# A change to a kernel

A Trainium2 kernel in raw Bass. Each change is traced through the code before it is run; then its result is given, and at the end why.

## The inputs

From the reference program:

~~~python
kernel_name = 'mk_seq_preln_d1_jaxref_r8_9dc5e4'
~~~

The reference program's inputs, by name, type and shape:

~~~text
L0_attn_x: float32 [4, 1024, 128]
L0_attn_Wq: float32 [1024, 128]
L0_attn_Wk: float32 [1024, 128]
L0_attn_Wv: float32 [1024, 128]
L0_attn_Wo: float32 [128, 1024]
L0_attn_bo: float32 [128]
L0_ffn_w_gate: float32 [352, 128]
L0_ffn_w_up: float32 [352, 128]
L0_ffn_w_down: float32 [128, 352]
~~~

## The kernel

This version passes the check below. Parts that the changes do not touch are left out, as marked.

~~~python
import math
from contextlib import ExitStack
import concourse.bass as bass
from concourse import mybir
F32 = mybir.dt.float32
F32R = mybir.dt.float32r
BF16 = mybir.dt.bfloat16
F16 = mybir.dt.float16
U32 = mybir.dt.uint32
ALU = mybir.AluOpType
ACT = mybir.ActivationFunctionType
AX = mybir.AxisListType
P = 128
B, N, DIM = 4, 1024, 128
HEADS, DH = 16, 64
FF = 352
PAIRS = HEADS // 2
NPAIR = B * PAIRS
TILES = B * N // P
TB = N // P
HALF = N // 2
JT = N // P
IT = HALF // P
# ... lines 24 to 36 left out
MB, X0, X1 = range(3)
JOBS = [("m", MB, (0, 0), (0, 1), (0, 0)), ("k0", X0, (0, 1), (0, 2), (0, 2)), ("k1", MB, (0, 2), (0, 3), (0, 3)),
        ("q0", MB, (0, 4), (0, 5), (0, 5)), ("q1", X0, (0, 5), (0, 6), (0, 6)),
        ("m", MB, (1, 0), (1, 1), (1, 0)), ("t0", X1, (1, 1), (1, 2), None), ("x", MB, (1, 3), (1, 4), None),
        ("o0", X0, (1, 5), None, (1, 6)), ("t1", X1, (1, 5), (1, 6), None), ("h0", MB, (1, 6), (1, 7), None),
        ("m", MB, (2, 0), (2, 1), (2, 0)), ("g0", X0, (2, 1), (2, 2), (2, 2)), ("h1", X1, (2, 1), (2, 2), None),
        ("w0", X1, (2, 1), (2, 2), None), ("w2", X1, (2, 1), (2, 2), None), ("u0", X1, (2, 2), None, (2, 3)),
# ... lines 44 to 50 stand in the diff
AT_H_BEGIN, AT_H = ((3, 6),), ((0, 2), (0, 3), (0, 6), (1, 2), (1, 3))
AT_LN_STATS, AT_LN_MEAN, AT_LN = ((1, 2), (1, 6)), (1, 7), ((1, 2), (1, 4), (2, 0), (2, 2))
AT_W = ((1, 2), (1, 2), (1, 4), (1, 6), (1, 6), (1, 6))
AT_W2 = ((2, 2), (2, 2), (2, 4), (2, 6), (2, 6), (2, 6))
# ... lines 55 to 60 stand in the diff
VALUES = {1: ((0, 0),), 2: ((0, 1),), 3: ((0, 2),), 4: ((1, 0),), 5: ((0, 3),), 6: ((1, 1),), 7: ((1, 2), (1, 3))}
W_TURNS = ((1, 0), (0, 0), (2, 0), (2, 1), (1, 1), (0, 1))
def wait(eng, sem, n):
    if isinstance(n, int) and n <= 0:
        return
    eng.wait_ge(sem, n)
def flags(r):
    return 2 <= r <= NPAIR + 1, 1 <= r <= NPAIR, r < NPAIR
# ... lines 69 to 77 stand in the diff
        return prev
    if name in "xgu":
        return ffn_two(r, 1) is not None
    if name in "hd":
        return ffn_two(r, 2) is not None
    if name == "n":
        return 2 <= r <= 2 * (B - 1) and r % 2 == 0
# ... lines 85 to 102 stand in the diff
def job_ahead(r, k, s, bank):
    for back in range(2):
        places = [(JOBS[m][ON_PE], m) for m in range(len(JOBS)) if r >= back and JOBS[m][1] == bank and runs(r - back, m)
                  and (back or JOBS[m][ON_PE] < (k, s))]
        if places:
            place, m = max(places)
            return m, back, (r - back, *place)
    return None
def maxima_ahead(r, k, s):
    for back in range(r + 1):
        for a in reversed(range(8)):
            at = (a // 2, 4 * (a % 2))
            if (back or at <= (k, s)) and has_max(r - back, at[0]):
                return 4 * (4 * (r - back - 1) + at[0] + 2) + 2 * (a % 2), (r - back, *at)
    return None
def jobs_at(engine, r, k, s):
    return [n for n, job in enumerate(JOBS) if job[engine] == (k, s) and runs(r, n)]
def build(nc, x, wq, wk, wv, wo, bo, w_gate, w_up, w_down, out):
    with ExitStack() as ctx:
# ... lines 122 to 127 left out
        ident = sb("ident", [P, P])
        x2 = sb("x2", [P, B, TB, DIM])
        xT = [sb(f"xT_{part}", [P, B, N], F16) for part in ("high", "low")]
# ... lines 131 to 133 left out
        half = sb("minus_half", [P, TB])
# ... lines 135 to 144 left out
        q_parts = [sb(f"q_{part}", [P, N], F16) for part in ("high", "low")]
        k_parts = [sb(f"k_{part}", [P, N], F16) for part in ("high", "low")]
        w_scale = sb("w_scale", [P, 3, PAIRS])
        qk_scale = sb("qk_scale", [P, PAIRS])
        head_top = sb("head_top", [PAIRS, 2])
        head_diag = sb("head_diag", [PAIRS, 2, PAIRS])
        ones_8 = sb("ones_8", [PAIRS, P])
        exp_scale = sb("exp_scale", [P, 2, PAIRS])
        k_inv = sb("k_inv", [P, PAIRS])
        k_scale = sb("k_scale", [P, PAIRS])
        lift = sb("lift", [P, 1])
        w_inv = sb("w_inv", [P, 3, PAIRS])
        wT = [sb(f"wT_{part}", [P, 3, PAIRS, P], F16) for part in ("high", "low")]
        wo_s = sb("wo_s", [P, PAIRS, DIM])
# ... lines 159 to 162 left out
        negm = [sb(f"negm{n}", [P, IT]) for n in range(2)]
        m_high = [sb(f"m_high{n}", [IT, P], F16) for n in range(2)]
        m_low = [sb(f"m_low{n}", [IT, P], F16) for n in range(2)]
        den = sb("den", [P, 2, IT])
        rden = sb("rden", [P, 2, IT])
        o_raw = [sb(f"o_raw{n}", [P, IT, VC]) for n in range(2)]
        o_n = [sb(f"o_n{n}", [P, TB, 2 * DH]) for n in range(2)]
# ... lines 170 to 201 left out
        s_dqh = [sem(f"q_high_placed{h}") for h in range(2)]
        s_dql = [sem(f"q_low_placed{h}") for h in range(2)]
        s_dkh = [sem(f"k_high_placed{h}") for h in range(2)]
# ... lines 205 to 216 left out
        s_pv = sem("pv_done")
        s_on = sem("o_normalised")
        s_dn = sem("sums_made")
        s_nr = sem("norm_step")
        s_ot = sem("oT_made")
        s_x2 = sem("x2_added")
        s_bo = sem("bias_added")
        mb_ready = [sem(f"mb_ready{n}") for n in range(3)]
        s_out = sem("out_written")
        w_banks = [st[0], st[1], st[0], st[1], ob, mb[MB]]
# ... lines 227 to 234 stand in the diff
            if name[0] in "qk":
                return s_lo, 4 * g + (0 if name[0] == "k" else 2) + c + 1
# ... lines 237 to 245 stand in the diff
                return ffn.s_we, c + 1
            if name[0] in "xd":
                return ffn.taken[name[0]], ffn_two(g, 1 if name == "x" else 2) + 1
            if name[0] in ffn.taken:
                return ffn.taken[name[0]], 2 * ffn_two(g, 2 if name[0] == "h" else 1) + c + 1
            return s_mr, 4 * (g - 1) + unit + 2
        x_t = x.rearrange("b (t p) d -> p b t d", p=P)
        out_t = out.rearrange("b (t p) d -> p (b t) d", p=P)
        block = ctx.enter_context(nc.Block())
        def rounds(eng, body):
            def alone(r):
                body(r, r, (r + 1) % 2)
            for r in range(NPAIR + 2):
                alone(r)
        @block.sync
        def _(sp):
            sp.dma_start(x2[:, 0, :, :], x_t[:, 0, :, :]).then_inc(s_x[0], 16)
            for m, w in ((1, wk), (0, wq), (2, wv)):
                sp.dma_start(w_raw[:, m, :, :], w.rearrange("(a p) d -> p a d", p=P)).then_inc(s_wl[m], 16)
            sp.dma_start(bo_b[:, :], bo.partition_broadcast(P)).then_inc(s_c, 16)
            sp.dma_start(wo_s[:, :, :], wo.rearrange("a p d -> p a d")).then_inc(s_wl[3], 16)
            for b in range(1, B):
                sp.dma_start(x2[:, b, :, :], x_t[:, b, :, :]).then_inc(s_x[b], 16)
            ffn.load(sp, w_gate, w_up, w_down)
# ... lines 270 to 276 stand in the diff
                        sp.dma_start(q_hm[n][part:part + 1, half * HALF:(half + 1) * HALF]
                                     .rearrange("a (t i) -> a t i", t=IT), rows[u][:, :]).then_inc(s_md[u], 16)
                if r == 0:
                    sp.wait_ge(s_qz, 4)
                if cur:
                    place_max(0)
                if nxt:
                    n = 2 * (1 - q)
                    wait(sp, s_hi, 4 * g + 2)
                    for h in range(2):
                        high = k_parts[0][h * DH:(h + 1) * DH, :]
                        sp.dma_start(k_hh[n + h][0:DH, :], high).then_inc(s_dkh[h], 16)
                        sp.dma_start(k_hh[n + h][DH:P, :], high).then_inc(s_dkh[h], 16)
# ... lines 290 to 294 left out
                if nxt:
                    wait(sp, s_hi, 4 * g + 4)
                    for h in range(2):
                        high = q_parts[0][h * DH:(h + 1) * DH, :]
                        sp.dma_start(q_hl[n + h][0:DH, :], high).then_inc(s_dqh[h], 16)
                        if r:
                            sp.dma_start(q_hm[n + h][DH:P, :], high).then_inc(s_dqh[h], 16)
# ... lines 302 to 306 left out
                if ffn_two(r, 2) is not None:
                    ffn.store(sp, out_t, s_out, x2, ffn_two(r, 2))
# ... lines 309 to 311 left out
            ffn.sync(sp, out_t, s_out, x2)
        @block.gpsimd
        def _(pool):
            pool.memset(half[:, :], -0.5).then_inc(s_hf, 1)
            pool.memset(minus[:, :], -1.0).then_inc(s_hf, 1)
            pool.memset(eps[:, :], LN_EPS).then_inc(s_hf, 1)
            pool.memset(ident[:, :], 0.0).then_inc(s_id, 1)
            pool.wait_ge(s_id, 1)
            pool.affine_select(out=ident[:, :], in_=ident[:, :], compare_op=ALU.not_equal, fill=1.0,
# ... lines 321 to 325 left out
            ffn.constants(pool)
            pool.wait_ge(s_hf, 3)
            def root(b):
# ... lines 329 to 331 left out
                pool.tensor_tensor(rstd[:, :], var_eps[:, :], half[:, :], ALU.pow).then_inc(s_rs, 1)
# ... lines 333 to 335 left out
            def bias(b):
                pool.wait_ge(s_xn, 4 * (b + 1))
                pool.tensor_tensor(x2[:, b, :, :], x2[:, b, :, :],
# ... lines 339 to 349 left out
            pool.tensor_tensor(wo_s[:, :, :], wo_s[:, :, :], w_scale[:, 2, :].unsqueeze(2).to_broadcast([P, PAIRS, DIM]),
# ... lines 351 to 356 left out
            def round_(g, r, q):
                prev, cur, nxt = flags(r)
                for k in range(4):
                    for s in range(SLOTS):
# ... lines 361 to 363 left out
                        if ffn_two(r, 0) is not None and (k, s) == AT_ROOT:
                            ffn.root(pool, ffn_two(r, 0))
# ... lines 366 to 373 left out
            ffn.gpsimd(pool)
        @block.tensor
        def _(pe):
            pe.wait_ge(s_id, 2)
            def turn_x(bank, b, c):
                pe.wait_ge(s_xn, 4 * b + 2 * c + 2)
                for t in range(4):
                    last = pe.transpose(bank[:, t * P:(t + 1) * P], xn[:, 4 * c + t, :], ident[:, :])
                return last
            def turn_w(m, h, bank):
                for a in range(4):
                    last = pe.transpose(bank[:, a * P:(a + 1) * P], w_raw[:, m, 4 * h + a, :], ident[:, :])
                last.then_inc(s_wt, 1)
            pe.wait_ge(s_ks, 1)
            pe.transpose(sm_banks[0][0:PAIRS, 0:P], qk_scale[:, :], ident[:, :]).then_inc(s_kt, 1)
            turn_x(mb[X0], 0, 0).then_inc(s_xt, 1)
            pe.wait_ge(s_kh, 1)
            turn_w(1, 0, st[0])
            turn_x(mb[MB], 0, 1).then_inc(s_xt, 1)
            pe.wait_ge(s_ks, 4)
            pe.matmul(sm_banks[0][:, P:P + 2 * PAIRS], ones_8[:, :], head_diag[:, :, :].rearrange("c h a -> c (h a)"),
# ... lines 395 to 397 left out
            def turn_rest():
# ... lines 399 to 405 left out
                turn_w(0, 1, mb[MB])
            def of_pair(w, m, g):
                return w[:, m, bass.ds(g % PAIRS, 1), :].rearrange("p a n -> p (a n)")
            def of_batch(x, g, at, n):
                return x[:, bass.ds(g // PAIRS, 1), at:at + n].rearrange("p a n -> p (a n)")
            def job(name, g, r, q, n):
                bank = mb[JOBS[n][1]]
                c = int(name[1:] or 0)
                before = job_before(r, n)
                maxima = maxima_ahead(r, *JOBS[n][ON_PE]) if JOBS[n][1] != MB else None
                if maxima is not None and (before is None or maxima[1] > (r - before[1], *JOBS[before[0]][ON_PE])):
                    wait(pe, s_mx, maxima[0] + 1)
                elif before is not None:
# ... lines 419 to 421 left out
                if r == 0 and name[0] in "kq":
                    pe.wait_ge(s_xe, c + 1)
                    pe.wait_ge(s_we, 1 + "kq".index(name[0]))
                if name[0] in "qk":
                    for w, a in ((0, 0), (0, 1), (1, 0)):
                        last = pe.matmul(bank[:, :], of_pair(wT[w], "qk".index(name[0]), g), of_batch(xT[a], g, c * HALF, HALF),
                                         start=(w == 0 and a == 0), stop=(w == 1))
                elif name[0] == "v":
                    for t in range(4):
                        for a, w in ((0, 0), (0, 1), (1, 0)):
# ... lines 432 to 445 stand in the diff
                elif name[0] == "w":
                    last = ffn.turn_weights(pe, bank, c, ident)
                elif name[0] in "xguhd":
                    last = ffn.job(pe, name[0], c, bank, ffn_two(r, 2 if name[0] in "hd" else 1), ident)
                else:
                    unit = JOBS[n][ON_PE][0]
                    wait(pe, s_mx, 4 * (4 * (g - 1) + unit + 2))
                    last = pe.transpose(bank[0:IT, 0:P], negm[(unit + 1) % 2][:, :], ident[:, :])
                last.then_inc(mb_ready[JOBS[n][1]], 1)
            def round_(g, r, q):
                prev, cur, nxt = flags(r)
                if r == 1:
                    pe.wait_ge(s_init, 4)
# ... lines 459 to 472 stand in the diff
                            if last is not None and (earlier is None or last[2] >= earlier[1]):
                                wait(pe, *taken(last[0], g - last[1]))
                        for a in range(2):
                            pair = 4 * (unit + 2) + 2 * d + a
                            wait(pe, s_mx, pair - 1)
                            t = half * IT + 2 * d + a
                            for h, q_rows in enumerate((q_hl[n], q_hm[n])):
# ... lines 480 to 483 left out
                    for s in range(SLOTS):
# ... lines 485 to 487 left out
                        if cur:
                            n = 2 * q + head
                            if s == 0:
                                wait(pe, s_md[k % 2], 32 * (2 * (g - 1) + k // 2 + 1))
                                if half == 0:
                                    wait(pe, s_dkl[head], 16 * g)
                                    wait(pe, s_dql[head], 16 * g)
                            wait(pe, s_ex, 32 * (g - 1) + slot - 1)
                            pe.matmul(st[s % 2][:, :], k_hh[n][:, s * P:(s + 1) * P],
                                      q_hl[n][:, half * HALF:(half + 1) * HALF], start=True, stop=False)
                            pe.matmul(st[s % 2][:, :], k_l1[n][:, s * P:(s + 1) * P],
# ... lines 499 to 505 stand in the diff
                                    wait(pe, s_ex, 8 * unit)
                                    if k == 1:
                                        wait(pe, s_v, 2 * g)
                                if (low, t) == (1, 0):
                                    wait(pe, s_lp, JT * unit)
                                o = t * VC
                                for j in range(JT):
                                    v_j = v[pq][:, j, ph, :]
# ... lines 514 to 523 left out
                            if s == SLOTS - 1:
                                last.then_inc(s_pv, 1)
                        for n in jobs_at(ON_PE, r, k, s):
                            job(JOBS[n][0], g, r, q, n)
# ... lines 528 to 531 left out
                if r == W_QUANT[2][0]:
                    pe.wait_ge(ffn.s_we, 3)
            rounds(pe, round_)
            ffn.tensor(pe, ident)
        @block.scalar
        def _(act):
# ... lines 538 to 545 left out
            for a in range(PAIRS):
                last = nc.scalar.activation(w_raw[:, 0, a, :], w_raw[:, 0, a, :], ACT.Copy, scale=w_inv[:, 0, a:a + 1])
            last.then_inc(s_ws[0], 1)
            act.wait_ge(s_xt, 1)
            high_x(0, 0, mb[X0])
            high_w(0)
            act.wait_ge(s_xt, 2)
            high_x(0, 1, mb[MB])
            high_w(1)
# ... lines 555 to 561 stand in the diff
                        wait(act, s_dqh[h], 32 * g)
                    nc.scalar.activation(q_parts[0][:, cols], bank[:, :], ACT.Copy).then_inc(s_hi, 1)
                elif name[0] == "k":
                    if g == 0:
                        act.wait_ge(s_ks, 8)
                    wait(act, mb_ready[JOBS[m][1]], ready)
                    for h in range(2 * (1 - c)):
                        wait(act, s_dkh[h], 32 * g)
                    nc.scalar.activation(k_parts[0][:, cols], bank[:, :], ACT.Copy,
                                         scale=k_scale[:, g % PAIRS:g % PAIRS + 1]).then_inc(s_hi, 1)
                elif name[0] == "t":
                    wait(act, mb_ready[JOBS[m][1]], ready)
                    nc.scalar.activation(oT[:, cols], bank[:, :], ACT.Copy).then_inc(s_ot, 1)
                elif name[0] == "v":
                    wait(act, mb_ready[JOBS[m][1]], ready)
                    nc.scalar.activation(v[1 - q][:, 4 * c:4 * c + 4, :, 2:2 + DH],
                                         bank[:, :].rearrange("p (t h d) -> p t h d", t=4, h=2), ACT.Copy).then_inc(s_vh, 1)
                elif name[0] == "n":
                    wait(act, mb_ready[JOBS[m][1]], ready)
                    high_x(r // 2, c, bank)
                elif name[0] == "w":
                    wait(act, mb_ready[JOBS[m][1]], ready)
                    ffn.take_weights(bank, c)
                elif name[0] in "xgh":
                    wait(act, mb_ready[JOBS[m][1]], ready)
                    ffn.take_scalar(name[0], c, bank)
                elif name[0] == "m":
                    wait(act, mb_ready[JOBS[m][1]], ready)
                    nc.scalar.activation(m_high[(JOBS[m][ON_PE][0] + 1) % 2][:, :], bank[0:IT, 0:P],
                                         ACT.Copy, scale=1.0 / MAX_UNIT).then_inc(s_mh, 1)
            def normed(b, c):
# ... lines 593 to 595 left out
                for t in range(2 * c, 2 * c + 2):
                    last = nc.scalar.activation(xn[:, t, :], x2[:, b, t, :], ACT.Identity, bias=nmr[:, t:t + 1],
                                                scale=rstd[:, t:t + 1])
                last.then_inc(s_xn, 1)
            def out_taken(g, q, k):
                at = output_of(g, q, k)[0]
                wait(act, s_pv, at + 1)
                nc.scalar.activation(o_raw[k % 2][:, :, :].rearrange("p t n -> p (t n)"), ob[:, 0:IT * VC], ACT.Copy
                                     ).then_inc(s_ob, 1)
            def round_(g, r, q):
                prev, cur, nxt = flags(r)
                for k in range(4):
                    unit = 4 * (g - 1) + k
                    for s in range(SLOTS):
                        if s == 0 and (prev if k < 2 else cur):
                            out_taken(g, q, k)
                        if 2 <= r <= 2 * (B - 1) and r % 2 == 0 and (k, s) in AT_LN:
                            normed(r // 2, AT_LN.index((k, s)))
                        ffn.beside_scalar(act, r, (k, s))
                        if ffn_two(r, 0) is not None and (k, s) == AT_NORM:
                            ffn.normed(act, x2, ffn_two(r, 0))
                        for n in jobs_at(ON_ACT, r, k, s):
                            take(JOBS[n][0], g, r, q, n)
                        if r == 0 and (k, s) == (1, 3):
                            wait(act, s_hi, 4)
                            for h in range(2):
                                act.dma_start(q_hm[h][DH:P, :], q_parts[0][h * DH:(h + 1) * DH, :]).then_inc(s_dqh[h], 16)
                        if r == 0 and (k, s) == (3, 3):
                            for n in range(2, 6):
                                high_w(n)
                        if cur:
# ... lines 627 to 633 stand in the diff
                            scaled(g, q, k, 2 * (s - 3))
            def scaled(g, q, k, first):
                at, pq, head, tile = output_of(g, q, k)
                wait(act, s_nr, at + 1)
                for t in range(first, first + 2):
                    last = nc.scalar.activation(o_n[pq][:, tile + t, head * DH:(head + 1) * DH], o_raw[k % 2][:, t, 1:VC],
                                                ACT.Copy, scale=rden[:, k % 2, t:t + 1])
                last.then_inc(s_on, 1)
            rounds(act, round_)
            ffn.scalar(act)
        @block.vector
        def _(dve):
            def ln_stats(b, c):
# ... lines 647 to 649 left out
                for t in range(4 * c, 4 * c + 4):
                    last = nc.vector.bn_stats(stats[:, t, :], x2[:, b, t, :])
# ... lines 652 to 658 left out
            def ln(b, c):
                if c == 0:
                    dve.wait_ge(s_rs, 2)
                for t in range(2 * c, 2 * c + 2):
                    last = nc.vector.tensor_scalar(xn[:, t, :], x2[:, b, t, :], mv[:, t, 0:1], rstd[:, t:t + 1],
# ... lines 664 to 695 left out
            def head_tops():
                dve.wait_ge(s_kt, 1)
                nc.vector.tensor_reduce(head_top[:, :], sm_banks[0][0:PAIRS, 0:P].rearrange("a (h d) -> a h d", h=2),
# ... lines 699 to 702 left out
                nc.vector.tensor_tensor(head_diag[:, :, :], ident[0:PAIRS, 0:PAIRS].unsqueeze(1).to_broadcast([PAIRS, 2, PAIRS]),
                                        head_top[:, :].unsqueeze(2).to_broadcast([PAIRS, 2, PAIRS]), ALU.mult).then_inc(s_ks, 1)
            def head_scales():
                dve.wait_ge(s_kt, 2)
                tops = sm_banks[0][:, P:P + 2 * PAIRS].rearrange("p (h a) -> p h a", h=2)
# ... lines 708 to 721 left out
            low_x(0, 0, mb[X0])
            low_w(0)
            head_scales()
            low_x(0, 1, mb[MB])
# ... lines 726 to 728 left out
            def take(name, g, r, q, m):
                bank, c = mb[JOBS[m][1]], int(name[1:] or 0)
# ... lines 731 to 737 left out
                elif name[0] == "k":
# ... lines 739 to 741 left out
                    nc.vector.scalar_tensor_tensor(out=k_parts[1][:, cols], in0=bank[:, :],
                                                   scalar=k_scale[:, g % PAIRS:g % PAIRS + 1], in1=k_parts[0][:, cols],
                                                   op0=ALU.mult, op1=ALU.subtract).then_inc(s_lo, 1)
                elif name[0] == "m":
                    u, number = (JOBS[m][ON_PE][0] + 1) % 2, 4 * (g - 1) + JOBS[m][ON_PE][0] + 2
                    wait(dve, s_mh, number)
                    nc.vector.scalar_tensor_tensor(out=m_low[u][:, :], in0=bank[0:IT, 0:P], scalar=1.0 / MAX_UNIT,
                                                   in1=m_high[u][:, :], op0=ALU.mult, op1=ALU.subtract).then_inc(s_mr, 1)
                elif name[0] == "v":
                    part = v[1 - q][:, 4 * c:4 * c + 4, :, :]
                    wait(dve, s_vh, 2 * g + c + 1)
                    nc.vector.tensor_tensor(part[:, :, :, 2 + DH:2 + 2 * DH], bank[:, :].rearrange("p (t h d) -> p t h d", t=4, h=2),
                                            part[:, :, :, 2:2 + DH], ALU.subtract).then_inc(s_v, 1)
# ... lines 755 to 768 stand in the diff
                wait(dve, s_ob, at + 1)
                nc.vector.tensor_scalar(den[:, k % 2, :], o_raw[k % 2][:, :, 0], EPS_LIFTED, None, ALU.add).then_inc(s_dn, 1)
                wait(dve, s_dn, at + 1)
                nc.vector.reciprocal(rden[:, k % 2, :], den[:, k % 2, :]).then_inc(s_nr, 1)
            def round_(g, r, q):
                prev, cur, nxt = flags(r)
                for k in range(4):
                    unit = 4 * (g - 1) + k
                    for s in range(SLOTS):
                        if has_max(r, k) and s % 4 < 2:
                            pair = 4 * (unit + 2) + 2 * (s // 4) + s % 4
                            wait(dve, s_sm, 2 * (pair + 1))
                            banks = sm[:, 2 * (1 - s % 4):2 * (1 - s % 4) + 2, :]
                            nc.vector.tensor_reduce(negm[k % 2][:, pair % 4:pair % 4 + 1], banks.rearrange("p a n -> p (a n)"),
# ... lines 783 to 785 left out
                        for n in jobs_at(ON_DVE, r, k, s):
                            take(JOBS[n][0], g, r, q, n)
# ... lines 788 to 790 left out
                        if 1 <= r < 2 * B - 1 and r % 2:
                            if (k, s) in AT_LN_STATS:
                                ln_stats((r + 1) // 2, AT_LN_STATS.index((k, s)))
                            if (k, s) == AT_LN_MEAN:
                                ln_mean((r + 1) // 2)
                        for n, (at, places) in enumerate(W_QUANT):
                            for part, place in enumerate(places):
# ... lines 798 to 812 stand in the diff
            ffn.vector(dve, x2)
ALL_BUT_LAST = -1
class Ffn:
    STEPS = 10
    LATE = (TILES - EARLY) // 2
    def __init__(self, nc, sb, sem, st, sm, ob, mb, probs, p_low, xn, ln_small, ln_consts):
        self.nc = nc
        self.gate, self.up, self.turn, self.down = st, sm, ob, mb
        self.wgu = sb("wgu", [P, 6, DIM])
        self.wd = sb("wd", [P, FF])
        self.wguT = sb("wguT", [P, 2, FF])
        self.wdT = sb("wdT", [P, 3, DIM])
        self.eps, self.half, self.minus = ln_consts
        self.spare = sb("spare", [P, 1])
        w = 2 * FF
        small = sb("q_small", [P, 3, 2 * FF // QB])
# ... lines 829 to 835 left out
        flat, at = xn[:, :, :].rearrange("p t d -> p (t d)"), FF
        self.th = flat[:, 0:FF]
        self.xq, self.xqT1 = flat[:, at:at + 2 * DIM], flat[:, at + 2 * DIM:at + 4 * DIM]
        flat = self.wgu[:, :, :].rearrange("p c d -> p (c d)")
        self.ha = flat[:, 0:FF]
        self.hq = sb("hidden", [P, 2 * FF])
        self.hT1 = sb("hiddenT", [P, 2, 3, P])
        nb = 2 * FF // QB
        small = self.wd[:, 0:4 * nb].rearrange("p (a n) -> p a n", a=4)
        flat = probs[0][:, :, :].rearrange("p a b -> p (a b)")
        self.big = [(small[:, 0, :], small[:, 2 + n, :], small[:, 1, :],
                     flat[:, n * 2 * FF:(n + 1) * 2 * FF], flat[:, 2 * N:2 * N + 2 * FF]) for n in range(2)]
        self.xqT = flat[:, 3 * N:4 * N]
        flat = probs[1][:, :, :].rearrange("p a b -> p (a b)")
        self.sg, self.ga, *self.h = (flat[:, n * 2 * FF:(n + 1) * 2 * FF].rearrange("p (t n) -> p t n", t=2)
# ... lines 851 to 854 left out
        self.g2 = flat[:, N:N + 2 * FF].rearrange("p (t n) -> p t n", t=2)
# ... lines 856 to 865 left out
        self.s_th = sem("tanh_made")
        self.s_ha = sem("gate_taken")
        self.s_hm = sem("hidden_made")
        self.s_hT = sem("hT1_made")
        self.s_fin = sem("tile_final")
        self.taken = {"x": self.s_xqT, "g": self.s_ha, "u": self.s_hm, "h": self.s_hT, "d": self.s_fin}
# ... lines 872 to 882 left out
    def load(self, sp, w_gate, w_up, w_down):
        sp.wait_ge(self.s_wz, 1)
        for n, w in enumerate((w_gate, w_up)):
            sp.dma_start(self.wgu[:, 3 * n:3 * n + 2, :], w[0:2 * P, :].rearrange("(c p) d -> p c d", p=P)
                         ).then_inc(self.s_wl, 16)
            sp.dma_start(self.wgu[0:FF - 2 * P, 3 * n + 2, :], w[2 * P:FF, :]).then_inc(self.s_wl, 16)
# ... lines 889 to 891 left out
    def quant(self, dve, scratch, data, width, at, part=None):
# ... lines 893 to 900 left out
        if part in (ALL_BUT_LAST, 0):
# ... lines 902 to 904 left out
        if part in (ALL_BUT_LAST, 1):
# ... lines 906 to 911 left out
        if part in (ALL_BUT_LAST, 2):
            dve.wait_ge(q, at + 5)
            nc.vector.tensor_scalar(w.bitcast(U32), v.bitcast(U32), EXPONENT, None, ALU.bitwise_and).then_inc(q, 1)
        if part == ALL_BUT_LAST:
# ... lines 916 to 921 left out
        if part == 3:
            dve.wait_ge(q, at + 7)
            nc.vector.scalar_tensor_tensor(out=v, in0=w, scalar=MAGIC_HALF, in1=v, op0=ALU.max, op1=ALU.add).then_inc(q, 1)
        if part == 4:
# ... lines 926 to 928 left out
        if part == 5:
            dve.wait_ge(q, at + 9)
            nc.vector.tensor_tensor(blocks(data), blocks(v), spread(scale), ALU.mult).then_inc(q, 1)
    def lift_steps(self, act, width, at):
        w = self.small[4][:, 0:width]
        act.wait_ge(self.s_q, at + 6)
        self.nc.scalar.activation(w, w, ACT.Copy, scale=MAGIC_HALF).then_inc(self.s_q, 1)
    def beside_scalar(self, act, r, here):
        for n, (at, places) in enumerate(W_QUANT):
            if r == at and here == AT_W_LIFT[places]:
                self.lift_steps(act, FF if n == 2 else 3 * DIM, self.STEPS * n)
        n = ffn_two(r, 0)
# ... lines 941 to 947 stand in the diff
            dve.wait_ge(self.s_wl, 16 * 5)
        if part == 0:
            wait(dve, self.s_q, self.STEPS * n)
        w = self.wd[:, :] if n == 2 else self.wgu[:, 3 * n:3 * n + 3, :].rearrange("p c d -> p (c d)")
        self.quant(dve, self.small, w, FF if n == 2 else 3 * DIM, self.STEPS * n, part)
    def turn_weights(self, pe, bank, n, ident):
        pe.wait_ge(self.s_q, self.STEPS * (n + 1))
        for c, (at, m) in enumerate(FFC):
            if n == 2:
                last = pe.transpose(bank[0:m, c * P:(c + 1) * P], self.wd[:, at:at + m], ident[:, :])
            else:
                last = pe.transpose(bank[:, at:at + m], self.wgu[0:m, 3 * n + c, :], ident[0:m, 0:m])
        return last
    def take_weights(self, bank, n):
        nc = self.nc
        if n == 2:
            for c, (at, m) in enumerate(FFC):
                last = nc.scalar.activation(self.wdT[0:m, c, :], bank[0:m, c * P:(c + 1) * P], ACT.Copy)
        else:
            last = nc.scalar.activation(self.wguT[:, n, :], bank[:, 0:FF], ACT.Copy)
        last.then_inc(self.s_we, 1)
    def two(self, x2, n):
        return x2[:, :, :, :].rearrange("p b t d -> p (b t) d")[:, 2 * n:2 * n + 2, :]
    def steps(self, n, hidden):
        return self.STEPS * (3 + hidden) + 2 * self.STEPS * n
    def beside_vector(self, dve, x2, r, here):
        nc = self.nc
        n = ffn_two(r, 1)
        if n is not None:
# ... lines 977 to 989 stand in the diff
        n = ffn_two(r, 0)
        if n is not None:
            x = self.two(x2, n)
            if here == AT_STATS:
                for t in range(2):
                    last = nc.vector.bn_stats(self.st1[:, t, :], x[:, t, :])
# ... lines 996 to 1001 left out
            for part, place in enumerate(AT_X):
                if here == place:
                    if part == 0:
                        dve.wait_ge(self.s_xn, n + 1)
                    self.quant(dve, self.small, self.xq[:, :], 2 * DIM, self.steps(n, False), part)
    def root(self, pool, n):
# ... lines 1008 to 1010 left out
        pool.tensor_tensor(self.rs1[:, :], self.ve1[:, :], self.half[:, 0:2], ALU.pow).then_inc(self.s_rt, 1)
# ... lines 1012 to 1014 left out
    def normed(self, act, x2, n):
        x = self.two(x2, n)
# ... lines 1017 to 1021 left out
    def job(self, pe, name, t, bank, n, ident):
        if name == "x":
            pe.wait_ge(self.s_q, self.steps(n, False) + self.STEPS)
            for t in range(2):
                last = pe.transpose(bank[:, t * P:(t + 1) * P], self.xq[:, t * DIM:(t + 1) * DIM], ident[:, :])
            return last
        if name in "gu":
            if name == "g":
                pe.wait_ge(self.s_xqT, n + 1)
            return pe.matmul(bank[:, 0:FF], self.xqT1[:, t * P:(t + 1) * P], self.wguT[:, int(name == "u"), :],
                             start=True, stop=True)
        if name == "h":
            pe.wait_ge(self.s_q, self.steps(n, True) + self.STEPS)
            for c, (at, m) in enumerate(FFC):
                last = pe.transpose(bank[0:m, c * P:(c + 1) * P], self.hq[:, t * FF + at:t * FF + at + m], ident[:, :])
            return last
        for t in range(2):
            pe.wait_ge(self.s_hT, 2 * n + t + 1)
            for c, (at, m) in enumerate(FFC):
# ... lines 1041 to 1043 left out
    def take_scalar(self, name, t, bank):
# ... lines 1045 to 1047 left out
        elif name == "g":
            nc.scalar.activation(self.th[:, :], bank[:, 0:FF], ACT.Tanh, scale=0.5).then_inc(self.s_th, 1)
        else:
            m = FFC[2][1]
            nc.scalar.activation(self.hT1[:, t, 0:2, :].rearrange("p c n -> p (c n)"), bank[:, 0:2 * P], ACT.Copy)
            nc.scalar.activation(self.hT1[0:m, t, 2, :], bank[0:m, 2 * P:3 * P], ACT.Copy).then_inc(self.s_hT, 1)
    def take_vector(self, dve, name, t, bank, x2, n):
# ... lines 1055 to 1060 stand in the diff
            dve.wait_ge(self.s_ha, 2 * n + t + 1)
            nc.vector.scalar_tensor_tensor(out=self.hq[:, t * FF:(t + 1) * FF], in0=self.ha[:, :], scalar=0.5,
                                           in1=bank[:, 0:FF], op0=ALU.mult, op1=ALU.mult).then_inc(self.s_hm, 1)
        else:
            x = self.two(x2, n).rearrange("p t d -> p (t d)")
            nc.vector.tensor_tensor(x, x, bank[:, 0:2 * DIM], ALU.add).then_inc(self.s_fin, 1)
    def store(self, sp, out_t, s_out, x2, n):
        sp.wait_ge(self.s_fin, n + 1)
        sp.dma_start(out_t[:, 2 * n:2 * n + 2, :], self.two(x2, n)).then_inc(s_out, 16)
    def sync(self, sp, out_t, s_out, x2):
        for i in range(self.LATE):
            sp.wait_ge(self.s_lf, 2 * i + 2)
            sp.dma_start(out_t[:, EARLY + 2 * i:EARLY + 2 * i + 2, :], x2[:, B - 1, 2 * i:2 * i + 2, :]).then_inc(s_out, 16)
# ... lines 1074 to 1076 left out
    def late_data(self, j):
        if j < 2:
            return self.xn[:, 4 * j:4 * j + 4, :].rearrange("p t d -> p (t d)"), HALF
        return self.h[j % 2][:, :, :].rearrange("p t n -> p (t n)"), 2 * FF
# ... lines 1081 to 1088 left out
    def gpsimd(self, pool):
        def root(c):
# ... lines 1091 to 1095 left out
            pool.tensor_tensor(self.rs8[:, tiles], self.ve8[:, tiles], self.half[:, tiles], ALU.pow).then_inc(self.s_rt, 1)
# ... lines 1097 to 1110 left out
    def tensor(self, pe, ident):
        def turn_x(c):
            pe.wait_ge(self.s_lq, c + 1)
            for t in range(4):
                last = pe.transpose(self.turn[c][:, t * P:(t + 1) * P], self.xn[:, 4 * c + t, :], ident[:, :])
            last.then_inc(self.s_xt, 1)
        def gate_up(i):
            pe.wait_ge(self.s_xe, i // 2 + 1)
            for t in range(2):
                wait(pe, self.s_h, 2 * (i - 1) + t + 1)
                x_t = self.xc[i][:, t * P:(t + 1) * P]
                pe.matmul(self.gate[t][:, 0:FF], x_t, self.wguT[:, 0, :], start=True, stop=True)
                pe.matmul(self.up[t][:, 0:FF], x_t, self.wguT[:, 1, :], start=True, stop=True).then_inc(self.s_gu, 1)
        def down(i):
            pe.wait_ge(self.s_lq, 3 + i)
            for t in range(2):
                for c, (at, n) in enumerate(FFC):
                    last = pe.transpose(self.turn[t][0:n, c * P:(c + 1) * P], self.h[i % 2][:, t, at:at + n], ident[:, :])
                last.then_inc(self.s_ht, 1)
            for t in range(2):
                pe.wait_ge(self.s_he, 2 * i + t + 1)
                wait(pe, self.s_lf, 2 * (i - 1) + t + 1)
                for c, (at, n) in enumerate(FFC):
# ... lines 1134 to 1144 left out
    def scalar(self, act):
# ... lines 1146 to 1149 left out
        def tanh(i):
            for t in range(2):
                act.wait_ge(self.s_gu, 2 * i + t + 1)
                wait(act, self.s_lg, 2 * i)
                nc.scalar.activation(self.sg[:, t, :], self.gate[t][:, 0:FF], ACT.Tanh, scale=0.5).then_inc(self.s_si, 1)
                nc.scalar.activation(self.g2[:, t, :], self.gate[t][:, 0:FF], ACT.Copy, scale=0.5).then_inc(self.s_si, 1)
# ... lines 1156 to 1161 left out
        for i in range(self.LATE):
            if i + 2 < self.LATE:
                tanh(i + 2)
            for t in range(2):
                act.wait_ge(self.s_ht, 2 * i + t + 1)
                for c, (at, n) in enumerate(FFC):
                    last = nc.scalar.activation(self.hT[0:n, t, c, :], self.turn[t][0:n, c * P:(c + 1) * P], ACT.Copy)
                last.then_inc(self.s_he, 1)
    def late_stats(self, dve, x2, c):
        nc = self.nc
        tiles = range(4 * c, 4 * c + 4)
        for t in tiles:
            last = nc.vector.bn_stats(self.st8[:, t, :], x2[:, B - 1, t, :])
        last.then_inc(self.s_st, 1)
        dve.wait_ge(self.s_st, 2 * TWOS + 2 * c + 1)
        for t in tiles:
            last = nc.vector.bn_aggr(self.mv8[:, t, :], self.st8[:, t, :])
        last.then_inc(self.s_st, 1)
    def late_x(self, dve, x2, c):
        nc = self.nc
        dve.wait_ge(self.s_rt, 4 * TWOS + 2 * c + 2)
        for t in range(4 * c, 4 * c + 4):
            last = nc.vector.tensor_scalar(self.xn[:, t, :], x2[:, B - 1, t, :], self.mv8[:, t, 0:1], self.rs8[:, t:t + 1],
                                           ALU.subtract, ALU.mult)
        last.then_inc(self.s_xn, 1)
        dve.wait_ge(self.s_xn, TWOS + c + 1)
        self.quant(dve, self.big[c], *self.late_data(c), self.late_q(c), ALL_BUT_LAST)
    def vector(self, dve, x2):
        nc = self.nc
        def add(i):
            for t in range(2):
                dve.wait_ge(self.s_dn, 2 * i + t + 1)
                dst = x2[:, B - 1, 2 * i + t, :]
                nc.vector.tensor_tensor(dst, dst, self.down[t][:, 0:DIM], ALU.add).then_inc(self.s_lf, 1)
        for i in range(self.LATE):
            h = self.h[i % 2]
            wait(dve, self.s_ht, 2 * (i - 1))
            for t in range(2):
                dve.wait_ge(self.s_lg, 2 * i + t + 1)
                nc.vector.tensor_tensor(h[:, t, :], self.ga[:, t, :], self.up[t][:, 0:FF], ALU.mult).then_inc(self.s_h, 1)
# ... lines 1202 to 1210 left out
def kernel(L0_attn_x, L0_attn_Wq, L0_attn_Wk, L0_attn_Wv, L0_attn_Wo, L0_attn_bo, L0_ffn_w_gate, L0_ffn_w_up,
# ... lines 1212 to 1215 left out
    arrays = {
# ... lines 1217 to 1220 left out
        "wo": np.ascontiguousarray(np.asarray(L0_attn_Wo).T.reshape(PAIRS, P, DIM)),
# ... lines 1222 to 1231 left out
~~~

## The check

Each version is built for the chip and then run in the instruction-level simulator with its race detector on. The run must end, and the outputs must be finite and agree with the reference within bounds. A version can fail by a data race, a semaphore race, a deadlock, NaN or inf, wrong values, a read of memory that it has not written, or a refusal by the build. The simulator fills memory that was never written with NaN and refuses most reads of bytes that still belong to an earlier tile.

## Change 1, to the kernel above

~~~diff
--- before.py
+++ after.py
@@ -44,7 +44,11 @@
         ("o1", MB, (2, 3), None, (2, 4)), ("d", X0, (2, 5), None, (2, 6)), ("n0", X0, (2, 5), (2, 6), (2, 6)),
         ("m", MB, (3, 0), (3, 1), (3, 0)), ("g1", X0, (3, 1), (3, 2), (3, 2)), ("w1", X1, (3, 1), (3, 2), None),
         ("n1", X1, (3, 1), (3, 2), (3, 2)), ("u1", X1, (3, 2), None, (3, 3)), ("v0", MB, (3, 3), (3, 4), (3, 4)),
-        ("v1", X0, (3, 5), (3, 6), (3, 6))]
+        ("v1", X0, (3, 5), (3, 6), (3, 6)),
+        ("g1", X0, (2, 5), (2, 6), (2, 6)), ("u1", X1, (2, 6), None, (2, 7)),
+        ("t0", X1, (3, 5), (3, 6), None), ("o0", X0, (3, 6), None, (3, 7)),
+        ("h0", MB, (0, 2), (0, 3), None), ("h1", X1, (0, 3), (0, 4), None), ("d", X0, (0, 5), None, (0, 6))]
+LAST = len(JOBS) - 7
 ON_PE, ON_ACT, ON_DVE = 2, 3, 4
 AT_ROOT, AT_STATS, AT_NORM = (2, 3), (2, 2), (2, 5)
 AT_X, AT_X_END = ((2, 7), (3, 2), (3, 3), (3, 6)), ((0, 2), (0, 6))
@@ -55,6 +59,7 @@
 W_QUANT = ((5, AT_W), (7, AT_W2), (8, AT_W))
 AT_W_LIFT = {AT_W: (1, 5), AT_W2: (2, 5)}
 AT_X_LIFT, AT_H_LIFT = (3, 5), (0, 5)
+AT_H_LAST, AT_H_LAST_LIFT = ((3, 0), (3, 0), (3, 1), (3, 3), (3, 4), (3, 5)), (3, 2)
 FIRST_FFN = PAIRS + 1
 EARLY = (B - 1) * TB
 TWOS = EARLY // 2
@@ -69,9 +74,15 @@
 def ffn_two(r, stage):
     at = r - FIRST_FFN - stage
     return at // 2 if at >= 0 and at % 2 == 0 and at // 2 < TWOS else None
+def whose(r, n):
+    return r if n >= LAST else r - 1
 def runs(r, n):
     prev, cur, nxt = flags(r)
     name = JOBS[n][0][0]
+    if n >= LAST:
+        return r == (NPAIR + 1 if name in "hd" else NPAIR)
+    if (JOBS[n][0] in ("g1", "u1") and r == NPAIR) or (JOBS[n][0] in ("t0", "o0", "h0", "h1", "d") and r == NPAIR + 1):
+        return False
     if name in "qkv":
         return nxt
     if name in "to":
@@ -85,18 +96,20 @@
     if name == "w":
         return r == W_QUANT[int(JOBS[n][0][1])][0]
     return cur if JOBS[n][ON_PE][0] < 3 else nxt
+def jobs_of(r, bank):
+    return sorted((m for m in range(len(JOBS)) if JOBS[m][1] == bank and runs(r, m)), key=lambda m: (JOBS[m][ON_PE], m))
 def job_before(r, n):
-    for back in range(2):
-        if r - back < 0:
-            return None
-        for m in reversed(range(n if back == 0 else len(JOBS))):
-            if JOBS[m][1] == JOBS[n][1] and runs(r - back, m):
-                return m, back
-    return None
-def job_ready(g, r, n):
-    def of(r, last=len(JOBS)):
-        return sum(1 for m in range(last) if JOBS[m][1] == JOBS[n][1] and runs(r, m))
-    return sum(of(a) for a in range(r)) + of(r) * (g - r) + of(r, n + 1)
+    here = jobs_of(r, JOBS[n][1])
+    at = here.index(n)
+    if at:
+        return here[at - 1], 0
+    earlier = jobs_of(r - 1, JOBS[n][1]) if r else []
+    return (earlier[-1], 1) if earlier else None
+def job_ready(r, n):
+    here = jobs_of(r, JOBS[n][1])
+    return sum(len(jobs_of(a, JOBS[n][1])) for a in range(r)) + here.index(n) + 1
+def head_half(r, k):
+    return (k % 2, k // 2) if r == NPAIR else (k // 2, k % 2)
 def has_max(r, k):
     prev, cur, nxt = flags(r)
     return cur if k < 2 else nxt
@@ -227,8 +240,9 @@
         ffn = Ffn(nc, sb, sem, st, sm_banks[0:2], sm_banks[2:4], [ob, mb[MB]], probs, p_low, xn,
                   (stats, mv, var_eps, rstd), (eps, half, minus))
         def output_of(g, q, k):
-            pq, pk = (q, k - 2) if k >= 2 else (1 - q, k + 2)
-            return 4 * (g - 1) + k - 2, pq, pk // 2, (pk % 2) * IT
+            pq, r, pk = (q, g, k - 2) if k >= 2 else (1 - q, g - 1, k + 2)
+            head, half = head_half(r, pk)
+            return 4 * (g - 1) + k - 2, pq, head, half * IT
         def taken(m, g):
             name, unit = JOBS[m][0], JOBS[m][ON_PE][0]
             c = int(name[1:] or 0)
@@ -237,9 +251,9 @@
             if name[0] == "v":
                 return s_v, 2 * g + c + 1
             if name[0] == "t":
-                return s_ot, 2 * (g - 2) + c + 1
+                return s_ot, 2 * (whose(g, m) - 1) + c + 1
             if name[0] == "o":
-                return s_x2, 2 * (g - 2) + c + 1
+                return s_x2, 2 * (whose(g, m) - 1) + c + 1
             if name[0] == "n":
                 return s_xe, 2 * (g // 2) + c + 1
             if name[0] == "w":
@@ -270,7 +284,7 @@
             def round_(g, r, q):
                 prev, cur, nxt = flags(r)
                 def place_max(k):
-                    head, half = (k + 1) // 2 % 2, (k + 1) % 2
+                    head, half = head_half(g if k < 3 else g + 1, (k + 1) % 4)
                     n, u = 2 * (q if k < 3 else 1 - q) + head, (k + 1) % 2
                     wait(sp, s_mr, 4 * (g - 1) + k + 2)
                     for part, rows in enumerate((m_high, m_low)):
@@ -432,14 +446,16 @@
                             last = pe.matmul(bank[:, t * P:(t + 1) * P], of_batch(xT[a], g, (4 * c + t) * P, P),
                                              of_pair(wT[w], 2, g), start=(w == 0 and a == 0), stop=(a == 1))
                 elif name[0] == "t":
-                    wait(pe, s_on, 8 * (g - 1) - 2 * (1 - c))
+                    pair, own = whose(g, n), whose(g, n) == g
+                    wait(pe, s_on, 8 * pair - (4 if pair == NPAIR else 2) * (1 - c))
                     for t in range(4):
-                        last = pe.transpose(bank[:, t * P:(t + 1) * P], o_n[1 - q][:, 4 * c + t, :], ident[:, :])
+                        last = pe.transpose(bank[:, t * P:(t + 1) * P], o_n[q if own else 1 - q][:, 4 * c + t, :], ident[:, :])
                 elif name[0] == "o":
-                    wait(pe, s_ot, 2 * (g - 2) + c + 1)
+                    pair = whose(g, n)
+                    wait(pe, s_ot, 2 * (pair - 1) + c + 1)
                     for t in range(4):
                         last = pe.matmul(bank[:, t * P:(t + 1) * P], oT[:, (4 * c + t) * P:(4 * c + t + 1) * P],
-                                         wo_s[:, bass.ds((g - 2) % PAIRS, 1), :].rearrange("p a n -> p (a n)"),
+                                         wo_s[:, bass.ds((pair - 1) % PAIRS, 1), :].rearrange("p a n -> p (a n)"),
                                          start=True, stop=True)
                 elif name[0] == "n":
                     last = turn_x(bank, r // 2, c)
@@ -459,14 +475,15 @@
                     pe.wait_ge(s_k1, 4)
                     pe.wait_ge(s_ws[3], 1)
                 for k in range(4):
-                    head, half = k // 2, k % 2
+                    head, half = head_half(g, k)
                     unit = 4 * (g - 1) + k
                     def scores(d):
-                        n = 2 * q + 1 if k < 2 else 2 * (1 - q)
-                        h = n % 2
-                        if k % 2 == 0 and d == 0:
-                            wait(pe, s_dkh[h], 32 * (g + (1 if k else 0)))
-                            wait(pe, s_dqh[h], 32 * (g + (1 if k else 0)))
+                        of = g if k < 2 else g + 1
+                        h, half = head_half(of, (k + 2) % 4)
+                        n = 2 * (q if k < 2 else 1 - q) + h
+                        if half == 0 and d == 0:
+                            wait(pe, s_dkh[h], 32 * of)
+                            wait(pe, s_dqh[h], 32 * of)
                         earlier = maxima_ahead(r, k, 4 * d - 1)
                         for bank in (X0, X1):
                             last = job_ahead(r, k, 4 * d, bank)
@@ -499,7 +516,7 @@
                                       q_hm[n][:, half * HALF:(half + 1) * HALF], start=False, stop=True
                                       ).then_inc(s_st, 1)
                         if prev if k == 0 else cur:
-                            pq, ph = (1 - q, 1) if k == 0 else (q, (k - 1) // 2)
+                            pq, ph = (1 - q, head_half(g - 1, 3)[0]) if k == 0 else (q, head_half(g, k - 1)[0])
                             for low, t in VALUES.get(s, ()):
                                 if (low, t) == (0, 0):
                                     wait(pe, s_ob, unit - 1)
@@ -555,7 +572,7 @@
             def take(name, g, r, q, m):
                 bank, c = mb[JOBS[m][1]], int(name[1:] or 0)
                 cols = slice(c * HALF, (c + 1) * HALF)
-                ready = job_ready(g, r, m)
+                ready = job_ready(r, m)
                 if name[0] == "q":
                     wait(act, mb_ready[JOBS[m][1]], ready)
                     for h in range(2 * (1 - c)):
@@ -627,7 +644,7 @@
                             wait(act, s_st, 32 * (g - 1) + 8 * k + s + 1)
                             if s == 0:
                                 wait(act, s_pv, unit - 1)
-                            pair, head = (g - 1) % PAIRS, k // 2
+                            pair, head = (g - 1) % PAIRS, head_half(g, k)[0]
                             nc.scalar.activation(probs[k % 2][:, s, :], st[s % 2][:, :], ACT.Exp, bias=lift[:, 0:1],
                                                  scale=exp_scale[:, head, pair:pair + 1]).then_inc(s_ex, 1)
                         if s in (3, 4) and (prev if k < 2 else cur):
@@ -755,14 +772,15 @@
                 elif name[0] == "n":
                     low_x(r // 2, c, bank)
                 elif name[0] in "gud":
-                    wait(dve, mb_ready[JOBS[m][1]], job_ready(g, r, m))
+                    wait(dve, mb_ready[JOBS[m][1]], job_ready(r, m))
                     ffn.take_vector(dve, name[0], c, bank, x2, ffn_two(r, 2 if name == "d" else 1))
                 elif name[0] == "o":
-                    dst = x2[:, bass.ds((g - 2) // PAIRS, 1), 4 * c:4 * c + 4, :].rearrange("p a t d -> p (a t d)")
-                    wait(dve, mb_ready[JOBS[m][1]], job_ready(g, r, m))
+                    pair = whose(g, m)
+                    dst = x2[:, bass.ds((pair - 1) // PAIRS, 1), 4 * c:4 * c + 4, :].rearrange("p a t d -> p (a t d)")
+                    wait(dve, mb_ready[JOBS[m][1]], job_ready(r, m))
                     if r <= 2 or r == FIRST_FFN:
                         dve.wait_ge(s_bo, 1 if r <= 2 else B)
-                    wait(dve, s_x2, 2 * (g - 2) + c)
+                    wait(dve, s_x2, 2 * (pair - 1) + c)
                     nc.vector.tensor_tensor(dst, dst, bank[:, :], ALU.add).then_inc(s_x2, 1)
             def reciprocals(g, q, k):
                 at = output_of(g, q, k)[0]
@@ -798,15 +816,16 @@
                                 if r == at and (k, s) == place:
                                     ffn.quant_weights(dve, n, part)
                         ffn.beside_vector(dve, x2, r, (k, s))
+                        if r == NPAIR and (k, s) == (3, 7):
+                            dve.wait_ge(s_x2, 2 * NPAIR - 1)
+                            ffn.late_stats(dve, x2, 0)
                         if r == NPAIR + 1:
-                            if (k, s) == (1, 7):
-                                dve.wait_ge(s_x2, 2 * NPAIR - 1)
-                                ffn.late_stats(dve, x2, 0)
+                            if (k, s) == (0, 0):
+                                dve.wait_ge(s_pv, 4 * NPAIR - 1)
+                                ffn.late_x(dve, x2, 0)
                             if (k, s) == (2, 7):
                                 dve.wait_ge(s_x2, 2 * NPAIR)
                                 ffn.late_stats(dve, x2, 1)
-                                dve.wait_ge(s_pv, 4 * NPAIR)
-                                ffn.late_x(dve, x2, 0)
                             if (k, s) == (3, 1):
                                 ffn.late_x(dve, x2, 1)
             rounds(dve, round_)
@@ -941,7 +960,10 @@
         if n is not None and here == AT_X_LIFT:
             self.lift_steps(act, 2 * DIM, self.steps(n, False))
         n = ffn_two(r, 2)
-        if n is not None and here == AT_H_LIFT:
+        if n is not None and r <= NPAIR and here == AT_H_LIFT:
+            self.lift_steps(act, 2 * FF, self.steps(n, True))
+        n = ffn_two(r, 1)
+        if n is not None and r == NPAIR and here == AT_H_LAST_LIFT:
             self.lift_steps(act, 2 * FF, self.steps(n, True))
     def quant_weights(self, dve, n, part):
         if n == 0 and part == 0:
@@ -977,13 +999,13 @@
             for part, place in enumerate(AT_X_END):
                 if here == place:
                     self.quant(dve, self.small, self.xq[:, :], 2 * DIM, self.steps(n, False), part + 4)
-            for part, place in enumerate(AT_H_BEGIN):
+            for part, place in enumerate(AT_H_LAST if r == NPAIR else AT_H_BEGIN):
                 if here == place:
                     if part == 0:
                         dve.wait_ge(self.s_hm, 2 * n + 2)
                     self.quant(dve, self.small, self.hq[:, :], 2 * FF, self.steps(n, True), part)
         n = ffn_two(r, 2)
-        if n is not None:
+        if n is not None and r <= NPAIR:
             for part, place in enumerate(AT_H):
                 if here == place:
                     self.quant(dve, self.small, self.hq[:, :], 2 * FF, self.steps(n, True), part + 1)
@@ -1055,6 +1077,7 @@
         nc = self.nc
         if name == "g":
             dve.wait_ge(self.s_th, 2 * n + t + 1)
+            wait(dve, self.s_hm, 2 * n + t)
             nc.vector.scalar_tensor_tensor(out=self.ha[:, :], in0=self.th[:, :], scalar=1.0, in1=bank[:, 0:FF],
                                            op0=ALU.add, op1=ALU.mult).then_inc(self.s_ha, 1)
         elif name == "u":
~~~

### Trace

1. The hunks, in order.
- `JOBS`: seven late entries: `g1` X0 (2,5), `u1` X1 (2,6), `t0` X1 (3,5), `o0` X0 (3,6), `h0` MB (0,2), `h1` X1 (0,3), `d` X0 (0,5).
- `AT_H_LAST`, `AT_H_LAST_LIFT`: hidden quant steps in round 32.
- `whose`, `runs`: late jobs run in round 32, `h` and `d` in round 33.
- `jobs_of`, `job_before`, `job_ready`: sorted by PE place; `mb_ready`.
- `head_half`: round 32 runs (h0,half0), (h1,half0), (h0,half1), (h1,half1).
- `output_of`, `taken`, `place_max`: `o_n`, `s_ot`, `s_x2`, `q_hm`.
- PE `t`, `o`, `scores`, `pq, ph`: `s_on`, `s_dkh`, `s_dqh`, banks X0, X1, `v`.
- ACT `ready`, `exp_scale` head; DVE `o`.
- `late_stats(0)` to (32,3,7), `late_x(0)` to (33,0,0): `self.xn`, `big[0]`, `s_pv`, `s_st`, `s_xn`, `s_q`.
- `Ffn`: lift, quant parts, new wait on `s_hm`.

2. Numbers. NPAIR = 32, FIRST_FFN = 9, TWOS = 12. For n = 11, stage 0 is round 31, stage 1 round 32, stage 2 round 33. In round 32 `nxt` is false, so `has_max(32, k)` holds for k < 2 only; in round 33 never.

3. Bank orders.
- Round 32, X0: `o0` (1,5), `g0` (2,1), late `g1` (2,5), late `o0` (3,6). The ordinary `d` at (2,5) does not run: `ffn_two(32,2)` has at = 21, odd; nor does `n0`, which runs only up to round 2 * (B - 1) = 6.
- Round 32, X1: `t0` (1,1), `t1` (1,5), `u0` (2,2), `u1` (2,6), `t0` (3,5).
- Round 33: MB `h0`, `o1`; X1 `h1` (0,3), `t1`; X0 `d` (0,5).
- Does sorting alter earlier rounds? The printed list is in place order per bank, and PE issues ties in index order, so `job_ready` matches. The wait on `before` sits in lines 419 to 421, left out.
- Late `g1` follows `g0`: `s_ha` 23, then `u1` follows `u0`: `s_hm` 23. Both come from DVE at (2,2) and (2,3), with no cycle.

4. Head order. Units of round 32 are 124 to 127. `scores` in round 31, k = 2: of = 32, unit 0, head 0, half 0, waits 1024, as before. At k = 3: unit 1 is now head 1, half 0, waiting `s_dkh[1]`, `s_dqh[1]` for 1024. Could SP be blocked ahead of those DMAs? `place_max(0)` and both `nxt` blocks are met by k = 0 events; the other `place_max` calls are left out, but the q DMA waits only `s_hi` 128 from (0,6) after them at worst `s_mr` from k ≤ 2. Main matmuls wait `s_dkl[head]` 512 at k = 0 and k = 1, each with half 0.

5. `s_on`. Two increments per unit; after unit u the count is 2(u+1). Late `t0`: pair 32, `8*32 - 4` = 252, units up to 125, which are both heads of tiles 0 to 3 in `o_n[q]`; ACT scales unit 125 at (3,3), (3,4). `t1` in round 33 waits 256. `s_ot`: 2·31+1 = 63 for late `t0`, its 63rd increment; `o0` waits 63, DVE waits `s_x2` 62 and raises it to 63, which `late_stats(0)` awaits at (3,7). The counts agree. `oT[:, 0:512]` was last read by `o0` at (1,5), ahead on PE of the `t0` that ACT awaits.

6. `s_q`. steps(11,True) = 260. Parts 0, 0+1 at (3,0), part 2 at (3,1) waits 265 and gives 266, ACT lift at (3,2) gives 267, parts 3, 4, 5 give 270. Late `h0` waits 270. `AT_X_END` ended at (0,6) with 260. The new `s_hm` wait of 2n+t (23 for `g1`) orders the rewrite of `ha` after `u0` read it.

7. `late_x(0)` scratch. `big[0]` uses `probs[0]` flat 0:704 and 2048:2752. The last use of `probs[0]` is unit 126 (k = 2), whose values increment `s_pv` to 127 at (32,3,last). The new wait is `4*NPAIR - 1` = 127, so that read is closed. Unit 127 uses `probs[1]`.

8. `late_x(0)` writes `self.xn[:, 0:4, :]`, which is flat 0:512 of `p_low[0]`, last read by the values of unit 126 and closed by the same wait for `s_pv` 127. The tensor `xn` is a separate one: `th` is `flat[:, 0:352]` of `xn`, `xq` is 352:608, `xqT1` is 608:864.
- `th`: ACT writes at (32,2,6), DVE waits `s_th` 24 and reads; `s_ha` 24 is awaited by `u1` on DVE. Closed.
- `xq`: read by the PE job `x` at (32,1,3); PE later makes `g1`, `u1`, which DVE awaits. Matmuls complete in order by the Trainium skill, "TensorE: Matmul & The Clock Gate". Closed.
- `xqT1` is in `xn` too, not in `self.xn`.

9. `small` for `big`: `self.wd[:, 0:4*nb]`. `wd` was last read by `w2` in round 8, long ordered. The in-round `self.small` is a separate tensor (`q_small` and left-out lines). If its wide scratch lies in `probs` or `p_low`, lines 829 to 835 decide it; they are left out.

10. The `s_q` order after the move. `late_x(0)` calls `quant(..., late_q(0), ALL_BUT_LAST)`; `late_q` and the choice of `q` are left out. If `q` is `s_q`, DVE has issued all its steps of the 270 by (32,3,5), and part 5 is the last. The first late step could increment while PE waits for 270: is the count then ambiguous? DVE is the only incrementer after the lift, which part 3 awaited, and `late_x` waits `s_xn` first. Increments stay in order.

11. `s_xn`, `s_st`, `s_rt`. `late_stats(0)` waits `s_st` 25; stats of n = 11 ended in round 31. `late_x(0)` waits `s_rt` 50 from `ffn.gpsimd`, which Pool reaches after its rounds; its last `root` is round 31, and lines 366 to 373 are left out. `s_xn` 13 follows ACT `normed` n = 11 from round 31, ordered through the quant chain. Are `st8`, `mv8`, `rs8` aliases of in-round buffers? They come from `ln_small`, last used by `normed(3)` in round 6.

12. Round 33 on DVE. At (0,0), `late_x(0)` runs the ALL_BUT_LAST branch, lines 916 to 921, left out. If a step there needs Pool or ACT tail code, a cycle could form: `ffn.scalar` runs only after ACT's round 33, which needs `s_nr` from DVE. The old placement at (2,7) came after those reciprocals. `ffn.gpsimd` lines 1097 to 1110 likely finish the quant; `s_lq` is awaited in `ffn.tensor` and `ffn.vector`, after the rounds. The printed lines show one wait for tail code, `s_rt` 50 from Pool's `ffn.gpsimd`, and none for ACT's.

13. Bank reuse in round 33. `h0` on MB follows `o1` (32,2,3), `s_x2` 62. `h1` follows `t0`, `s_ot` 63. `d` follows late `o0`, `s_x2` 63, and waits `s_hT` 23, 24. For X banks `maxima_ahead` returns round 32, (1,4), older than `before`, so `before` is used. `d` adds into tiles 22, 23 (batch 2), disjoint from batch 3. `t1` follows `h1`: `s_hT` 24. The tail's banks `st`, `sm_banks`, `ob`, `mb[MB]` come after these on PE as before.

14. Weighing. Every traced count agrees and no printed line shows a fault. The riskiest new access is `late_x(0)` overwriting `probs[0]` and `self.xn` three quarters of a round early; `dve.wait_ge(s_pv, 4 * NPAIR - 1)` closes both. Residual risk lies in left-out scratch layouts and in same-engine ordering; the latter would appear as a data race. The version is expected to pass.

Verdict before the run: it passes the check (chance of passing: 62 in 100).

### Result

The version passed the check.

## Why change 1 passed

A near version failed with a data race:

~~~text
RaceCondition: Single-core race (core 0)
WRITE(wgu) without proper synchronization with prior op READ(wgu) which is DVE instruction #1601, but this WRITE is only synchronized with DVE instructions through #1600.
Prior Instruction I-32109 : DVE TensorScalarPtr wait:S[gate_taken]>=23 out=[dt.float32@hidden_set:[[704, 128], [1, 352]]] in=[dt.float32@wgu_set:[[768, 128], [1, 352]], 0.5, dt.float32@sm_set+1536:[[2048, 128], [1, 352]]] op0=AluOpType.mult reverse0=False op1=AluOpType.mult reverse1=False apply_transpose=False is_tensor_scalar_addr=False is_scalar_tensor_tensor=True is_tensor_tensor_scan=False negate_second_output=False  update:S[hidden_made]++1
[cut]
~~~

From that version to this one:

~~~diff
--- before.py
+++ after.py
@@ -1078,4 +1078,5 @@
         if name == "g":
             dve.wait_ge(self.s_th, 2 * n + t + 1)
+            wait(dve, self.s_hm, 2 * n + t)
             nc.vector.scalar_tensor_tensor(out=self.ha[:, :], in0=self.th[:, :], scalar=1.0, in1=bank[:, 0:FF],
                                            op0=ALU.add, op1=ALU.mult).then_inc(self.s_ha, 1)
~~~

The weakest place was `self.ha`, which is `flat[:, 0:FF]` of `wgu`. On DVE the `u` step reads it and the next `g` step rewrites it. In rounds 10 to 30, `g1` stands at (3,1) on PE and waits on `s_mx` for the maxima at (3,0), which DVE makes after `u0` at (2,3). That chain likely ordered the rewrite in those rounds. Round 32 has no maxima at (3,0), since `has_max(32, 3)` is false, so before the change some other wait between (2,3) and (3,2) on DVE's path ordered it there; the printed lines do not settle which.

The change moves round 32's `g1` to (2,5) on PE and (2,6) on DVE. No maxima run there, so PE's bank wait likely covers only `g0` (`s_ha` 23), and `dve.wait_ge(self.s_th, 2 * n + t + 1)` carries no knowledge of `u0`.

The added `wait(dve, self.s_hm, 2 * n + t)` closes this. For n = 11, t = 1 it waits for 23, the increment made by `u0`. The near version lacks only this line. Its message names I-32109, which waits `gate_taken` >= 23, reads 352 columns of `wgu`, writes `hidden` and raises `hidden_made`: that is `u0` of n = 11. The racing write is cut from the message; the only printed write of `wgu` after that read is the late `g1`, the step that gains the wait.

The rule comes from the message: on DVE, a write after a read of the same bytes needs a wait or an explicit drain in between, and queue order does not count. The Trainium skill, "VectorE: DVE Perf Modes", measures only read-after-write on one engine; this order on a chip is not run.

The trace in hindsight. Step 6 decided it: the `s_hm` wait of 23 orders the rewrite of `ha` after the read by `u0`. It gave this one line, did not ask why the move to (2,6) made the wait necessary, and step 14 ranked `late_x(0)` as the riskiest access instead. The counts 252, 63, 260, 270 and 127 recompute. Steps 3, 4, 9, 10 and 12 rested on left-out lines; in step 11 "They come from `ln_small`" was a guess. The pass settles, for the simulator, the doubts on scratch aliasing (9), the `s_q` order (10) and a cycle through tail code (12).

To carry over. When a job is moved to earlier slots in a final round, list each scratch buffer it rewrites and find the semaphore chain from the last reader, even a reader on the same engine, because waits that covered it by accident at the old place may not stand before the new one.
